# A change to a kernel

A Trainium2 kernel in raw Bass. Each change is traced through the code before it is run; then its result is given, and at the end why.

## The inputs

From the reference program:

~~~python
kernel_name = 'mk_perceiver_d2_seqx_r4_c846f5'
~~~

The reference program's inputs, by name, type and shape:

~~~text
x: float32 [4, 256, 256]
ctx_1024: float32 [4, 4096, 256]
L0_xattn_w_q: float32 [256, 256]
L0_xattn_b_q: float32 [256]
L0_xattn_w_k: float32 [256, 256]
L0_xattn_b_k: float32 [256]
L0_xattn_w_v: float32 [256, 256]
L0_xattn_b_v: float32 [256]
L0_xattn_w_o: float32 [256, 256]
L0_xattn_b_o: float32 [256]
L0_attn_Wqkv_w: float32 [768, 256]
L0_attn_Wqkv_b: float32 [768]
L0_attn_conv_w: float32 [256, 256, 3]
L0_attn_conv_b: float32 [256]
L0_attn_out_w: float32 [256, 256]
L0_attn_out_b: float32 [256]
L0_ffn_Wqkv: float32 [6, 256, 3072]
L0_ffn_q_scale: float32 [6, 64]
L0_ffn_k_scale: float32 [6, 64]
L0_ffn_Wo: float32 [6, 1024, 256]
L0_ffn_ln_g: float32 [6, 256]
L0_ffn_ln_b: float32 [6, 256]
L0_ffn_W1: float32 [6, 256, 1364]
L0_ffn_b1: float32 [6, 1364]
L0_ffn_W2: float32 [6, 682, 256]
L0_ffn_b2: float32 [6, 256]
L1_xattn_Wq: float32 [256, 256]
L1_xattn_Wk: float32 [256, 256]
L1_xattn_Wv: float32 [256, 256]
L1_xattn_Wo: float32 [256, 256]
L1_xattn_bo: float32 [256]
L1_attn_conv_w: float32 [256, 4]
L1_attn_Wq: float32 [256, 128]
L1_attn_Wkg: float32 [256, 128]
L1_attn_Wv: float32 [256, 256]
L1_attn_Wg: float32 [256, 256]
L1_attn_bg: float32 [256]
L1_attn_Wout: float32 [256, 256]
L1_attn_aug_balance: float32 [128]
L1_ffn_gate_w: float32 [64, 256]
L1_ffn_gate_bias: float32 [64]
L1_ffn_w_gate: float32 [64, 256, 128]
L1_ffn_w_up: float32 [64, 256, 128]
L1_ffn_w_down: float32 [64, 128, 256]
~~~

## The kernel

This version passes the check below. Parts that the changes do not touch are left out, as marked.

~~~python
from contextlib import ExitStack
import numpy as np
import concourse.bass as bass
from concourse import mybir
F32 = mybir.dt.float32
F32R = mybir.dt.float32r
ALU = mybir.AluOpType
ACT = mybir.ActivationFunctionType
AX = mybir.AxisListType
P = 128
B, S, D = 4, 256, 256
N = B * S
NT = N // P
KC = D // P
H = 16
SK = 4096
LN_EPS = 1e-5
FIRST_T = NT - 2
NEG = -1e30
class Flow:
    def __init__(self, sem, step):
        self.sem, self.step, self.base, self.n = sem, step, 0, 0
    def one(self):
        self.n += 1
        return self.sem, self.step
class Waits:
    def __init__(self, engine):
        self.engine, self.passed = engine, {}
    def wait_ge(self, flow, n):
        value = flow.base + n * flow.step
        if n > 0 and self.passed.get(flow.sem.name, 0) < value:
            self.engine.wait_ge(flow.sem, value)
            self.passed[flow.sem.name] = value
class Core:
    def __init__(self, nc, ctx):
        self.nc, self.ctx, self.flows = nc, ctx, {}
    def flow(self, name, step=1):
# ... lines 38 to 53 left out
    def __init__(self, c):
        self.c = c
# ... lines 56 to 59 left out
    def act(self, act):
        pass
    def dve(self, dve):
        pass
    def pe(self, pe):
        pass
# ... lines 66 to 70 left out
        for n, (job, steps, late) in enumerate(jobs):
# ... lines 72 to 76 left out
    for job, _, _ in jobs:
# ... lines 78 to 89 left out
def tile_stats(c, dve, on, t, chain, var_ready=None):
# ... lines 91 to 101 left out
def stats_rstd(c, pool, on, var_ready, n=1):
# ... lines 103 to 107 left out
def normalise(c, dve, dst, normed, on=None, rest=None):
# ... lines 109 to 113 left out
def turn_pe(c, pe, on, src, banks, ready, turned, width=D, groups=NT // 4):
    K = width // P
# ... lines 116 to 123 left out
def turn_dve(dve, on, dst, banks, turned, out, groups=NT // 4):
# ... lines 125 to 127 left out
def turn_act(act, on, dst, banks, turned, out, groups=NT // 4):
    for g in range(groups):
        on.wait_ge(turned, KC * g + 2)
        act.activation(dst[:, 1, g * 512:(g + 1) * 512], banks[KC * g + 1][:, :],
                       ACT.Copy).then_inc(*out.one())
class Load(Stage):
    def __init__(self, c, x):
        super().__init__(c)
        self.x_in, self.ident_in = x
        self.loaded, self.chain = c.dma_flow("x_loaded"), c.flow("chain")
        self.ident_loaded = c.dma_flow("ident_loaded")
        self.var_ready, self.half = c.flow("var_ready"), c.flow("half")
# ... lines 140 to 144 left out
    def dve(self, dve):
        self.begin(dve)
        self.finish(dve)
# ... lines 148 to 150 left out
        c, on = self.c, Waits(dve)
# ... lines 152 to 158 left out
        on = Waits(pool)
# ... lines 160 to 164 left out
    def __init__(self, c, out):
        super().__init__(c)
        self.out, self.stored = out, c.dma_flow("stored")
    def sp(self, sp):
        on = Waits(sp)
# ... lines 170 to 173 left out
class Cross(Stage):
    KB = 1024
    CH = 512
    PC = 512
    NKB = SK // KB
    ITEMS = B * NKB
    DH = D // H
    ROWS = 3 * DH
    ALL_ROWS = ROWS + 2
    KEY_PART, QUERY_PART = (0, 1, 0), (0, 0, 1)
    KT = KB // P
    QUADS = H // 4
    SLOTS = QUADS * KT
    VW = DH + 1
# ... lines 188 to 192 left out
    AHEAD = (13, 14)
# ... lines 194 to 197 left out
    def __init__(self, c, name, ctx_t, wq, wk, wv, wo, bq, bk, bv, bo, kscratch, load=None):
# ... lines 199 to 202 left out
        KB, KT, VW, NKB, CH = self.KB, self.KT, self.VW, self.NKB, self.CH
        with ExitStack() as ctx:
            def sb(n, shape, dt=F32):
                return ctx.enter_context(nc.sbuf_tensor(f"{name}_{n}", shape, dt))
# ... lines 207 to 227 left out
            self.xt = sb("xt", [P, KC, N])
# ... lines 229 to 234 left out
        self.banks = [self.units[i // 2][:, i % 2, :] for i in range(4)]
# ... lines 236 to 247 left out
        self.normed, self.turned, self.rest = f("normed"), f("turned"), f("half")
        self.xt_dve, self.xt_act = f("xt_dve"), f("xt_act")
        self.full, self.dve_out, self.act_out = f("xa_full"), f("xa_dve_out"), f("xa_act_out")
        self.k_parts = f("xa_k_parts")
        self.sc_full, self.ex_done, self.pv_done = f("up_full"), f("l_xt"), f("down_full")
# ... lines 253 to 276 left out
        keys = self.keys(0, 0)
# ... lines 278 to 286 left out
        for step in self.keys(0, 1) + [("value", 0, t) for t in range(self.KT // 2)]:
# ... lines 288 to 348 left out
        self.use, self.place_of, self.away, self.before, self.chunk = {}, {}, {}, {}, {}
# ... lines 350 to 352 left out
        self.beside, last = {}, None
        first = [("side", self.side)] + [(f"{n}", self.units[2][:, n, :]) for n in range(2)]
        for step in self.plan:
# ... lines 356 to 416 left out
        x, on, c = self, Waits(sp), self.c
        ins = x.ins
        for step in x.plan:
# ... lines 420 to 503 left out
        x, on, c = self, Waits(pool), self.c
# ... lines 505 to 511 left out
        for step in x.plan:
# ... lines 513 to 552 left out
        x, on = self, Waits(act)
        DH = x.DH
        for step in x.plan:
# ... lines 556 to 639 left out
    def dve(self, dve):
        x, on, c = self, Waits(dve), self.c
        DH, VW, NKB = x.DH, x.VW, x.NKB
        for step in x.plan:
# ... lines 644 to 674 left out
            elif kind == "max":
                t, = a
                i, pair, qt, ch = x.max_of(t)
# ... lines 678 to 702 left out
            elif kind == "combine":
# ... lines 704 to 719 left out
                else:
                    on.wait_ge(x.o_chain, x.o_chain.n)
                    dve.reciprocal(x.rec[:, :, :], x.acc[:, :, :, DH]).then_inc(*x.o_chain.one())
# ... lines 723 to 725 left out
                    dve.tensor_tensor(at4, x.acc[:, :, :, 0:DH],
                                      x.rec[:, :, :].rearrange("p q (h o) -> p q h o", o=1)
                                      .to_broadcast([P, 2, 4, DH]), ALU.mult).then_inc(*x.o_chain.one())
# ... lines 729 to 753 left out
    def pe(self, pe):
        x, on, c = self, Waits(pe), self.c
        KT, NKB = x.KT, x.NKB
        for step in x.plan:
# ... lines 758 to 765 left out
            elif kind == "query":
                b, mt = a
                on.wait_ge(x.xt_dve, b // 2 + 1)
                on.wait_ge(x.xt_act, b // 2 + 1)
# ... lines 770 to 799 left out
            elif kind == "scores":
                n, = a
                quad, kt = divmod(n, KT)
# ... lines 803 to 806 left out
                for pair in range(2):
                    for odd in range(2):
                        rows = slice(64 * odd, 64 * odd + x.ALL_ROWS)
# ... lines 810 to 813 left out
            elif kind == "max":
                t, = a
                i, pair, qt, ch = x.max_of(t)
                b, unit = i // NKB, 2 * i + pair // 4
                on.wait_ge(x.xt_dve, NT // 4)
                on.wait_ge(x.xt_act, NT // 4)
# ... lines 820 to 823 left out
                for odd in range(2):
                    rows = slice(64 * odd, 64 * odd + x.ROWS)
# ... lines 826 to 830 left out
            elif kind == "weigh":
                n, = a
                quad, kt = divmod(n, KT)
                i, g = divmod(quad, 4)
                on.wait_ge(x.ex_done, n + 1)
                on.wait_ge(*x.away["value", i, kt // 2])
# ... lines 837 to 842 left out
                mm.then_inc(*x.pv_done.one())
            elif kind == "gather":
                m, = a
                on.wait_ge(x.o_done, m + 1)
                for q in range(2):
                    tr = pe.transpose(bank[:, q * P:(q + 1) * P], x.o_sb[:, m % 2, q * P:(q + 1) * P],
                                      c.ident[:, :])
                tr.then_inc(*x.full.one())
            elif kind == "max_rows":
                m, = a
                on.wait_ge(x.m_done, 3 * m + 3)
                for q in range(2):
                    tr = pe.transpose(bank[0:8, q * P:(q + 1) * P], x.m_cols[:, m % 2, q, :], c.ident[:, :])
                tr.then_inc(*x.full.one())
            elif kind == "turn_out":
# ... lines 858 to 862 left out
                for k in range(KC):
                    for q in range(2):
                        tr = pe.transpose(bank[:, (2 * k + q) * P:(2 * k + q + 1) * P],
                                          x.att[:, q, k * P:(k + 1) * P], c.ident[:, :])
                tr.then_inc(*x.full.one())
# ... lines 868 to 879 left out
class Attention:
    LAG = 3
    def __init__(self, c, name, ctx, banks, n_pt, at_once, rounds, skip):
        nc = c.nc
        self.c, self.at_once, self.rounds = c, at_once, rounds
        self.s_banks, self.t_banks, self.o_bank = banks
        self.keys, self.first, self.off = (P, 2 * P - skip), (0, skip), (0, P)
        self.place = (0, P + skip)
        self.width, self.n_pt, self.step = sum(self.keys), n_pt, P // at_once
        shared = 2 * P - skip
        self.weighed = ((True, False, slice(0, shared), slice(P, P + shared), 0),
                        (False, True, slice(P, shared), slice(0, P - skip), 1))
        if skip:
            self.weighed += (True, True, slice(shared, 2 * P), slice(P - skip, P), 1),
        self.turned_width = P + shared
        self.p = ctx.enter_context(nc.sbuf_tensor(f"{name}_p", [P, 5, 3 * P], F32))
        self.pt = ctx.enter_context(nc.sbuf_tensor(f"{name}_pt", [P, n_pt, 3 * P - skip], F32))
        self.stat = ctx.enter_context(nc.sbuf_tensor(f"{name}_stat", [P, 5, 4, 2], F32))
        f = c.flow
        self.s_full, self.low_done, self.exp_done = f("at_s_full"), f("at_low_done"), f("at_exp_done")
        self.div_dve, self.div_pool = f("at_div_dve"), f("at_div_pool")
        self.t_full, self.t_out = f("at_t_full"), f("at_t_out")
        self.pv_done, self.o_out = f("at_pv_done"), f("at_o_out")
    def steps(self, n0, heads):
        full = []
        for i in range(len(heads) + self.LAG + 1):
            out = []
            if i < len(heads):
                out.append(("front", n0 + i, *heads[i]))
            if 0 <= i - 1 < len(heads):
                out.append(("divide", n0 + i - 1, *heads[i - 1]))
            if 0 <= i - self.LAG < len(heads):
                if len(full) == self.at_once + 1:
                    out.append(("apply", full[0][0], full[0][1], tuple(h for _, _, h in full[:-1])))
                    full = full[-1:]
                n = n0 + i - self.LAG
                full.append((n, *heads[i - self.LAG]))
                out.append(("turn", n, *heads[i - self.LAG]))
            if i == len(heads) + self.LAG:
                out.append(("apply", full[0][0], full[0][1], tuple(h for _, _, h in full)))
            yield out
    def pe_step(self, pe, on, st, step):
        kind, n, b, h = step
        NS = len(self.s_banks)
        if kind == "front":
            s = self.s_banks[n % NS]
            on.wait_ge(self.low_done, 2 * (n - NS) + 2)
            for q in range(2):
                mm = pe.matmul(s[:, self.off[q]:self.off[q] + self.keys[q]], st.q_of(b, h, q),
                               st.k_of(b, h, self.first[q], self.keys[q]), start=True, stop=True)
            mm.then_inc(*self.s_full.one())
        elif kind == "turn":
            on.wait_ge(self.div_dve, 2 * n + 2)
            on.wait_ge(self.div_pool, n + 1)
            on.wait_ge(self.t_out, n - 1)
            for i in range(3):
                to = (i + 1) % 3 * P
                tr = pe.transpose(self.t_banks[n % 2][:, to:to + P], self.p[:, n % 5, i * P:(i + 1) * P],
                                  self.c.ident[:, :])
            tr.then_inc(*self.t_full.one())
        elif kind == "apply":
            heads, call = h, n // self.at_once
            round_ = call % self.rounds
            on.wait_ge(self.t_out, n + len(heads))
            if round_ == 0:
                on.wait_ge(self.o_out, call // self.rounds)
            for begins, ends, cols, keys, kt in self.weighed:
                for j, head in enumerate(heads):
                    mm = pe.matmul(self.o_bank[self.step * j:self.step * j + self.step, cols],
                                   st.v_of(b, kt, head), self.pt[:, (n + j) % self.n_pt, keys],
                                   start=begins and round_ == 0,
                                   stop=ends and round_ == self.rounds - 1)
            mm.then_inc(*self.pv_done.one())
    def dve_step(self, dve, on, st, step):
        kind, n, b, h = step
        t3 = self.stat[:, n % 5, :, :]
        if kind == "front":
            s = self.s_banks[n % len(self.s_banks)]
            on.wait_ge(self.s_full, n + 1)
            on.wait_ge(self.t_full, n - 4)
            for q in range(2):
                at = slice(self.off[q], self.off[q] + self.keys[q])
                to = slice(self.place[q], self.place[q] + self.keys[q])
                dve.tensor_tensor_reduce(self.p[:, n % 5, to], s[:, at], st.mask[:, at], st.minus_scale(b, h, q),
                                         -NEG, ALU.add, ALU.min,
                                         t3[:, 0, q:q + 1]).then_inc(*self.low_done.one())
        elif kind == "divide":
            on.wait_ge(self.exp_done, 2 * n + 2)
            dve.reciprocal(t3[:, 3, :], t3[:, 2, :]).then_inc(*self.div_dve.one())
            on.wait_ge(self.div_dve, 2 * n + 1)
            sv = self.p[:, n % 5, 0:P]
            dve.tensor_scalar(sv, sv, t3[:, 3, 0:1], None, ALU.mult).then_inc(*self.div_dve.one())
    def pool_step(self, pool, on, st, step):
        kind, n, b, h = step
        if kind == "divide":
            sv = self.p[:, n % 5, self.place[1]:3 * P]
            on.wait_ge(self.div_dve, 2 * n + 1)
            pool.tensor_scalar(sv, sv, self.stat[:, n % 5, 3, 1:2], None,
                               ALU.mult).then_inc(*self.div_pool.one())
    def act_step(self, act, on, st, step):
        kind, n, b, h = step
        t3 = self.stat[:, n % 5, :, :]
        if kind == "front":
            for q in range(2):
                low = self.p[:, n % 5, self.place[q]:self.place[q] + self.keys[q]]
                on.wait_ge(self.low_done, 2 * n + q + 1)
                act.activation(low, low, ACT.Exp, bias=t3[:, 0, q:q + 1], scale=-1.0,
                               accum_out=t3[:, 2, q:q + 1]).then_inc(*self.exp_done.one())
        elif kind == "turn":
            on.wait_ge(self.t_full, n + 1)
            if n >= self.n_pt:
                on.wait_ge(self.pv_done, (n - self.n_pt) // self.at_once + 1)
            act.activation(self.pt[:, n % self.n_pt, :], self.t_banks[n % 2][:, 0:self.turned_width],
                           ACT.Copy).then_inc(*self.t_out.one())
        elif kind == "apply":
            call = n // self.at_once
# ... lines 996 to 1001 stand in the diff
    STRIPS = 4
    SW = P // STRIPS
    DH = D // H
    def __init__(self, c, g, places, results):
# ... lines 1006 to 1011 stand in the diff
                return ctx.enter_context(nc.sbuf_tensor(f"ca_{n}", shape, dt))
            self.wq, self.wk, self.wo = (sb(n, [P, KC, D]) for n in ("wq", "wk", "wo"))
            self.wv = sb("wv", [P, KC, H * SW])
            self.cw = sb("cw", [P, 3, G, D])
            self.cols, self.own = sb("cols", [P, 5, G]), sb("own", [P, 2])
# ... lines 1017 to 1032 stand in the diff
        self.xt_dve, self.xt_act = f("xt_dve"), f("xt_act")
# ... lines 1034 to 1041 stand in the diff
            for half in range(2):
                out += [("q", (gr, half)), ("k", (gr, half))]
# ... lines 1044 to 1067 stand in the diff
        sp.dma_start(self.bv[:, :], g("ca_bv")).then_inc(*self.v_in.one())
        for dst, src in ((self.wq, "ca_wq"), (self.wk, "ca_wk"), (self.wo, "ca_wo")):
            sp.dma_start(dst[:, :, :], g(src).rearrange("(k p) n -> p k n", p=P)).then_inc(*self.w_in.one())
        sp.dma_start(self.cols[:, :, :],
                     g("ca_cols").rearrange("p (a b) -> p a b", a=5)).then_inc(*self.w_in.one())
        for dst, src in ((self.own, "ca_own"), (self.bo, "ca_bo")):
            sp.dma_start(dst[:, :], g(src)).then_inc(*self.w_in.one())
        sp.dma_start(self.cw[:, :, :, :],
                     g("ca_cw").rearrange("t (k p) n -> p t k n", p=P)).then_inc(*self.cw_in.one())
        sp.dma_start(self.mask[:, :], g("causal")).then_inc(*self.mask_in.one())
        self.blank_rows(sp)
    def pool(self, pool):
        on = Waits(pool)
        rstd_rest(self.c, pool, self.rest)
        on.wait_ge(self.normed, NT)
# ... lines 1083 to 1093 stand in the diff
        for e in range(LATER):
            sp.dma_start(self.places[e * CAP:(e + 1) * CAP, :], g("moe_blank")).then_inc(*self.blank.one())
# ... lines 1096 to 1137 stand in the diff
        turn_dve(dve, on, self.xt, self.banks, self.turned, self.xt_dve)
        on.wait_ge(self.v_in, 2)
        for kind, a, n, bank, _, _ in self.projections():
            if n == NT // 2:
                on.wait_ge(self.w_in, 6)
                for t in range(NT):
# ... lines 1144 to 1157 stand in the diff
                dve.tensor_scalar(self.k[:, gr, half * 512:half * 512 + 512], self.banks[bank][:, :],
                                  self.cols[:, 0, gr:gr + 1], None, ALU.add).then_inc(*self.pj_dve.one())
            else:
# ... lines 1161 to 1177 stand in the diff
            dve.tensor_tensor(c.x[:, t, :], c.x[:, t, :], self.banks[6 + t % 2][:, 0:D],
                              ALU.add).then_inc(*self.added.one())
            on.wait_ge(self.added, t + 1)
            tile_stats(c, dve, on, t, self.x_chain, self.var_ready)
        stats_end(c, dve, on, self.x_chain)
    def pe(self, pe):
        c, on = self.c, Waits(pe)
        turn_pe(c, pe, on, self.xn, self.banks, self.normed, self.turned)
        on.wait_ge(self.v_in, 2)
        uses = list(self.projections())
        for kind, a, n, bank, _, _ in uses:
            if kind == "v":
                half = a // 4
            else:
                on.wait_ge(self.w_in, 6)
                gr, half = a
            on.wait_ge(self.xt_dve, half + 1)
            on.wait_ge(self.xt_act, half + 1)
            if n >= 8:
                on.wait_ge(self.pj_dve, uses[n - 8][4])
                on.wait_ge(self.pj_act, uses[n - 8][5])
            for i in range(KC):
                if kind == "v":
                    l, r = self.xt[:, i, a * P:(a + 1) * P], self.wv[:, i, :]
                else:
                    w = self.wq if kind == "q" else self.wk
                    l, r = w[:, i, gr * P:(gr + 1) * P], self.xt[:, i, half * 512:half * 512 + 512]
                mm = pe.matmul(self.banks[bank][:, :], l, r, start=(i == 0), stop=(i == KC - 1))
# ... lines 1206 to 1231 stand in the diff
            for kk in range(self.G):
                mm = pe.matmul(self.banks[6 + t % 2][:, 0:D], self.cc[:, kk, b, 1 + qt * P:1 + (qt + 1) * P],
                               self.wo[:, kk, :], start=(kk == 0), stop=(kk == self.G - 1))
            mm.then_inc(*self.out_full.one())
def conv_attention(c, g, places, results):
    c.run(Conv(c, g, places, results))
    c.begin()
DEPTH = 6
WINDOW = 64
LH = 64
INNER = H * LH
FF = int(D * 4 * 2 / 3)
FC = -(-FF // P)
FFP = FC * P
FW = FC - 1
FT = FF - FW * P
W1 = (2 * FW + 1) * P
class Local(Stage):
    HP = H // 2
# ... lines 1251 to 1272 left out
    def __init__(self, c, g):
        super().__init__(c)
        nc, self.g, HP = c.nc, g, self.HP
        with ExitStack() as ctx:
            def sb(n, shape, dt=F32):
                return ctx.enter_context(nc.sbuf_tensor(f"lt_{n}", shape, dt))
# ... lines 1279 to 1284 left out
            self.mask = sb("mask", [P, 3 * P - WINDOW])
            self.next, self.xt = sb("next", [P, S]), sb("xt", [P, 2, 2, KC, S], F32R)
            self.r_qk = sb("r_qk", [P, 2, INNER])
            self.t_sq, self.t_rot = sb("t_sq", [P, 2, 512]), sb("t_rot", [P, 2, 512])
            self.nrm, self.rq = sb("nrm", [P, 2, 3, H]), sb("rq", [P, 2, 2, H])
            self.q_even, self.q_odd = sb("q_even", [P, 2, HP, S]), sb("q_odd", [P, 2, HP, S])
            self.kt, self.v = sb("kt", [P, 2, HP, S]), sb("v", [P, 2, INNER])
# ... lines 1292 to 1295 left out
            self.banks = [ctx.enter_context(nc.psum_tensor(f"lt_bank{i}", [P, 512], F32)) for i in range(8)]
            self.at = Attention(c, "lt", ctx, (self.banks[0:2], self.banks[2:4], self.banks[4]), 4, 2, 1, WINDOW)
# ... lines 1298 to 1306 left out
        self.zeros, self.p_zero = f("lt_zeros"), f("lt_p_zero")
        self.normed, self.tab_done, self.rest = f("normed"), f("lt_tab_done"), f("half")
# ... lines 1309 to 1319 left out
        self.use = {s: n for n, s in enumerate(banked)}
# ... lines 1321 to 1324 left out
        after, loads, splits, held = (self.gen_full, 0), 0, 0, [0, 0]
# ... lines 1326 to 1338 left out
    def order(self):
# ... lines 1340 to 1352 left out
        for half in range(2):
            put(("load_part", 0, 1, half))
        put(("park",))
        for half in range(2):
# ... lines 1357 to 1375 left out
        for n, half in enumerate(self.FIRST):
# ... lines 1377 to 1382 left out
        heads = self.at.steps(0, [(j, h) for j in range(len(jobs)) for h in range(H)])
# ... lines 1384 to 1386 left out
    def q_of(self, j, h, qt):
        q = self.q_odd if h % 2 else self.q_even
        return q[:, j % 2, h // 2, qt * P:(qt + 1) * P]
    def k_of(self, j, h, first, n):
        return self.kt[:, j % 2, h // 2, first:first + n]
    def v_of(self, j, t, h):
        return self.v[:, t, h * LH:(h + 1) * LH]
    def minus_scale(self, j, h, q):
        return self.rq[:, j % 2, q, h:h + 1]
    def keep(self, act, on, n, j, heads, bank):
        on.wait_ge(self.park_out, B)
        if j:
            on.wait_ge(self.gen_full, self.use["wo", *divmod(j - 1, B), 1] + 1)
        act.activation(self.ot[:, heads[0] // 2, :], bank[:, 0:S], ACT.Copy).then_inc(*self.at.o_out.one())
# ... lines 1401 to 1412 left out
    def sp(self, sp):
        c, g, on, y = self.c, self.g, Waits(sp), self.c.x
        for step in self.plan:
# ... lines 1416 to 1447 left out
            elif kind == "load_back":
                l, n = a
                dst, src = ((self.wo, "lt_wo"), (self.w1, "lt_w1"), (self.w2, "lt_w2"))[n]
                last = (("wo", l - 1, B - 1, 1), ("w1", l - 1, B - 1, FC - 1), ("w2", l - 1, B - 1, 1))[n]
                if l:
                    on.wait_ge(self.gen_full, self.use[last] + 1)
                sp.dma_start(dst[:, :, :],
                             g(src)[l].rearrange("(k p) n -> p k n", p=P)).then_inc(*self.wb_in[n].one())
            elif kind == "load_mask":
                sp.dma_start(self.mask[:, :], g("band")).then_inc(*self.mask_in.one())
# ... lines 1458 to 1474 left out
    def pool(self, pool):
        c, on = self.c, Waits(pool)
        rstd_rest(c, pool, self.rest)
        for step in self.plan:
# ... lines 1479 to 1486 left out
            elif kind == "norm":
# ... lines 1488 to 1494 left out
                if sec == 0:
                    on.wait_ge(self.rnorm, pn + 1)
                    on.wait_ge(self.at.exp_done, 2 * H * (j - 1))
# ... lines 1498 to 1507 left out
    def act(self, act):
        c, on = self.c, Waits(act)
        for b in range(B):
            act.activation(self.stowed_of(b), c.x[:, 2 * b:2 * b + 2, :], ACT.Copy).then_inc(*self.stowed.one())
            if b == 0:
                act.activation(self.next[:, :], c.ident[:, 0:1].to_broadcast([P, S]), ACT.Copy,
                               scale=0.0).then_inc(*self.zeros.one())
                on.wait_ge(self.zeros, 1)
                act.activation(self.next[:, 1:P + 1], c.ident[:, :], ACT.Copy).then_inc(*self.zeros.one())
        for step in self.plan:
# ... lines 1518 to 1526 left out
            elif kind == "clear":
                for q, rows in ((self.q_even, slice(64, 128)), (self.q_odd, slice(0, 64))):
                    act.activation(q[rows, :, :, :].rearrange("p a h s -> p (a h s)"),
                                   c.ident[rows, 0:1].to_broadcast([64, 2 * self.HP * S]), ACT.Copy,
                                   scale=0.0).then_inc(*self.zeros.one())
            elif kind == "split":
                l, sec, half = a
                on.wait_ge(self.wp_in[sec][half], KC * (l + 1))
                if l:
                    last = ("values", l - 1, B - 1, 1, half) if sec == 2 else ("proj", l - 1, B - 1, 1, sec, half)
# ... lines 1537 to 1548 left out
            elif kind == "turn":
                tile, sec, half = a[2:]
                src = bank[:, :].rearrange("p (j t) -> p j t", j=4)
# ... lines 1552 to 1568 left out
            elif kind == "gate":
# ... lines 1570 to 1573 left out
                for m in (mc, mc + 1):
# ... lines 1575 to 1579 left out
                    act.activation(self.gl[units, n % 2, :], self.bank(("w1", l, b, m))[gates, S:2 * S], ACT.Gelu,
                                   bias=self.ffc[gates, l, 1, m:m + 1]).then_inc(*self.gelu_done.one())
    def dve(self, dve):
        c, on, y = self.c, Waits(dve), self.c.x
# ... lines 1584 to 1590 left out
        for step in self.plan:
# ... lines 1592 to 1602 left out
            elif kind == "split":
                l, sec, half = a
                at = slice(half * 512, half * 512 + 512)
                for k, raw in enumerate(self.raw(half)):
                    on.wait_ge(self.w_high, KC * self.split[l, sec, half] - KC + k + 1)
                    low = dve.tensor_tensor(self.wp[:, 1, sec, k, at], raw, self.wp[:, 0, sec, k, at].bitcast(F32),
# ... lines 1609 to 1775 left out
        c, on = self.c, Waits(pe)
        for step in self.plan:
# ... lines 1778 to 1878 left out
class Gated(Stage):
    GROUPS = ((0, 1), (2, 3))
# ... lines 1881 to 1884 left out
            def sb(n, shape, dt=F32):
                return ctx.enter_context(nc.sbuf_tensor(f"gla_{n}", shape, dt))
# ... lines 1887 to 1896 left out
            self.own, self.last, self.past = sb("own", [P, NT, D]), sb("last", [P, NT, D]), sb("past", [P, 12, D])
# ... lines 1898 to 1903 left out
        self.normed, self.turned, self.rest = f("normed"), f("turned"), f("half")
        self.xt_dve, self.xt_act = f("xt_dve"), f("xt_act")
# ... lines 1906 to 1910 left out
        self.sums, self.scaled = f("lt_sum_max"), f("lt_rnorm")
# ... lines 1912 to 1924 left out
        for dst, src in ((self.w_in, "gla_win"), (self.w_out, "gla_wout")):
            sp.dma_start(dst[:, :, :],
                         g(src).rearrange("(k p) n -> p k n", p=P)).then_inc(*self.w_loaded.one())
        for dst, src in ((self.bg, "gla_bg"), (self.aug, "gla_aug")):
            sp.dma_start(dst[:, :], g(src)).then_inc(*self.w_loaded.one())
    def pool(self, pool):
        c, on = self.c, Waits(pool)
# ... lines 1932 to 1947 left out
        on = Waits(act)
        def steps(x, s, n=1):
            return x[:, 2 * s:2 * (s + n), :]
# ... lines 1951 to 1954 left out
        for n, (first, last) in enumerate(self.GROUPS):
# ... lines 1956 to 1995 left out
        c, on = self.c, Waits(dve)
        chain = self.chain
        q, km, kk, eg, t1, t2, o, v = self.q, self.km, self.kk, self.eg, self.t1, self.t2, self.o, self.v
        def linked(flow=chain):
            on.wait_ge(flow, flow.n)
        def steps(x, s, n=1):
            return x[:, 2 * s:2 * (s + n), :]
# ... lines 2003 to 2065 left out
        def spread(s):
            on.wait_ge(self.squared, s + 1)
            dve.tensor_reduce(stats(self.var, s), in_heads(steps(self.sq, s), DV), AX.X,
                              ALU.add).then_inc(*self.var_sum.one())
# ... lines 2070 to 2134 left out
        c, on = self.c, Waits(pe)
# ... lines 2136 to 2190 left out
EXPERTS, GROUPS, TOP_GROUPS, TOP = 64, 8, 4, 8
# ... lines 2192 to 2196 left out
TAKEN = -3e38
# ... lines 2198 to 2202 left out
class Experts(Stage):
    AHEAD = 6
# ... lines 2205 to 2215 left out
            def sb(n, shape, dt=F32):
                return ctx.enter_context(nc.sbuf_tensor(f"moe_{n}", shape, dt))
# ... lines 2218 to 2230 left out
            self.own = sb("own", [P, 2, 8, LATER])
            self.place, self.dest = sb("place", [P, 2, 2, 8], I32), sb("dest", [P, NT, 8], I32)
# ... lines 2233 to 2242 left out
        self.one, self.normed, self.turned = f("moe_one"), f("normed"), f("turned")
        self.rest = f("half")
        self.xt_dve, self.xt_act = f("xt_dve"), f("xt_act")
# ... lines 2246 to 2270 left out
        first = ((("up", u),) for u in range(self.AHEAD))
# ... lines 2272 to 2281 left out
        for step in later:
# ... lines 2283 to 2296 left out
        for n, step in enumerate(downs):
# ... lines 2298 to 2300 left out
        g, on = self.g, Waits(sp)
# ... lines 2302 to 2342 left out
        i, _ = self.slot(e)
# ... lines 2344 to 2349 left out
        for j, src in enumerate(("moe_wg", "moe_wu")):
# ... lines 2351 to 2357 left out
        on = Waits(pool)
        rstd_rest(self.c, pool, self.rest)
        for half in range(2):
# ... lines 2361 to 2396 left out
        (i, _), ip = self.slot(e), e % self.NWP
# ... lines 2398 to 2411 left out
        on = Waits(act)
        turn_act(act, on, self.xt, self.banks, self.turned, self.xt_act)
        for half in range(2):
# ... lines 2415 to 2456 left out
        c, on = self.c, Waits(dve)
# ... lines 2458 to 2641 left out
        c, on = self.c, Waits(pe)
# ... lines 2643 to 2737 left out
def scratch_tensors(nc):
    return {"keys": nc.dram_tensor("keys", (2 * B * (SK // 1024) + 2, 2, P, 1024), F32, kind="Internal").ap(),
            "parked": nc.dram_tensor("parked", (P, NT, D), F32, kind="Internal").ap(),
            "places": nc.dram_tensor("places", (PLACES, ROW), F32, kind="Internal").ap(),
            "results": nc.dram_tensor("results", (8 * N, D), F32, kind="Internal").ap()}
def strip_order():
    group, strip, second, d = np.indices((2, 4, 2, 16))
# ... lines 2745 to 2748 left out
    heads = w.reshape(w.shape[:-1] + (2, 2, 4, 16))
    for second in range(2):
# ... lines 2751 to 2755 left out
    second = np.arange(P) // 16 % 2
# ... lines 2757 to 2759 left out
    columns = [cols(b[D:2 * D][order])]
    for bias in (b[0:D], a["L0_attn_conv_b"]):
# ... lines 2762 to 2776 left out
    both = a["L0_ffn_W1"].reshape(DEPTH, D, 2, FF)
# ... lines 2778 to 2798 left out
    half = np.arange(0, LH, 2, dtype=f)
# ... lines 2800 to 2802 left out
    scale = base[None, :] ** ((t - S // 2) / f(32))[:, None]
# ... lines 2804 to 2828 left out
def build(nc, ins, out, scratch, first=0, last=5):
    with ExitStack() as ctx:
        c = Core(nc, ctx)
        sb = lambda n, shape, dt=F32: ctx.enter_context(nc.sbuf_tensor(n, shape, dt))
# ... lines 2833 to 2835 left out
        c.ident = sb("ident", [P, P])
# ... lines 2837 to 2887 left out
~~~

## The check

Each version is built for the chip and then run in the instruction-level simulator with its race detector on. The run must end, and the outputs must be finite and agree with the reference within bounds. A version can fail by a data race, a semaphore race, a deadlock, NaN or inf, wrong values, a read of memory that it has not written, or a refusal by the build. The simulator fills memory that was never written with NaN and refuses most reads of bytes that still belong to an earlier tile. The race detector takes semaphore waits and drains, with what follows from them, as order. Queue order serves between TensorE's matmuls and transposes, except in the row-tile case below; on another engine it does not order a compute instruction's write after an earlier compute instruction's read, whatever the distance. It also counts as data races, when nothing orders them, two engines on one PSUM bank and 32-partition quadrant, reads included; two matmuls from different row tiles of one tiling mode into one bank and quadrant; and two Pool instructions in which different Q7 cores both read or both write the same 16 partitions, the cores being counted from each operand's start partition. A wait on an engine's compute instruction covers its earlier compute instructions. Most reads of SBUF or PSUM bytes last written under another tensor's name are refused, padding included.

## Change 1, to the kernel above

~~~diff
--- before.py
+++ after.py
@@ -996,6 +996,123 @@
             if call % self.rounds == self.rounds - 1:
                 on.wait_ge(self.pv_done, call + 1)
                 st.keep(act, on, n, b, h, self.o_bank)
+class Strips:
+    NP, NPT = 10, 8
+    def __init__(self, c, ctx, banks):
+        nc = c.nc
+        self.c = c
+        self.s_banks, self.t_banks, self.o_bank, self.r_bank = banks
+        self.p = ctx.enter_context(nc.sbuf_tensor("ca_p", [P, self.NP, 3 * P], F32))
+        self.pt = ctx.enter_context(nc.sbuf_tensor("ca_pt", [P, self.NPT, 3 * P], F32))
+        self.low = ctx.enter_context(nc.sbuf_tensor("ca_low", [P, self.NP, 2], F32))
+        self.sums = ctx.enter_context(nc.sbuf_tensor("ca_sums", [P, 2, 2, 8], F32))
+        self.rec = ctx.enter_context(nc.sbuf_tensor("ca_rec", [P, 16], F32))
+        self.wide = ctx.enter_context(nc.sbuf_tensor("ca_wide", [P, 2, P], F32))
+        f = c.flow
+        self.s_full, self.low_done, self.exp_done = f("at_s_full"), f("at_low_done"), f("at_exp_done")
+        self.t_full, self.t_act, self.t_dve = f("at_t_full"), f("at_t_out"), f("at_div_dve")
+        self.pv_done, self.o_out = f("at_pv_done"), f("at_o_out")
+        self.rec_done, self.rec_full, self.o_scaled = f("at_div_pool"), f("up_full"), f("down_full")
+    def columns(self, q):
+        return slice(q * P, q * P + (q + 1) * P)
+    def pe(self, pe, on, st, first, groups):
+        for i in range(groups + 2):
+            if i < groups:
+                m = first + i
+                on.wait_ge(self.low_done, 8 * m)
+                for q in range(2):
+                    for j in range(4):
+                        mm = pe.matmul(self.s_banks[j][:, self.columns(q)], st.q_of(m, j, q), st.k_of(m, j, q),
+                                       start=True, stop=True)
+                mm.then_inc(*self.s_full.one())
+            if i >= 2:
+                m = first + i - 2
+                on.wait_ge(self.t_act, 2 * m + 2)
+                on.wait_ge(self.t_dve, 2 * m + 2)
+                if m % 2 == 0:
+                    on.wait_ge(self.o_out, m // 2)
+                for cols, keys, kt in ((slice(0, 2 * P), slice(P, 3 * P), 0), (slice(P, 2 * P), slice(0, P), 1)):
+                    for j in range(4):
+                        mm = pe.matmul(self.o_bank[32 * j:32 * j + 32, cols], st.v_of(m, j, kt),
+                                       self.pt[:, (4 * m + j) % self.NPT, keys],
+                                       start=kt == 0 and m % 2 == 0, stop=kt == 1 and m % 2 == 1)
+                mm.then_inc(*self.pv_done.one())
+                if m % 2 == 1:
+                    on.wait_ge(self.rec_done, 2 * (m // 2) + 2)
+                    on.wait_ge(self.o_scaled, m // 2)
+                    for q in range(2):
+                        tr = pe.transpose(self.r_bank[:, q * P:(q + 1) * P], self.wide[:, q, :],
+                                          self.c.ident[:, :])
+                    tr.then_inc(*self.rec_full.one())
+            if 1 <= i <= groups:
+                for n in range(4 * (first + i - 1), 4 * (first + i)):
+                    on.wait_ge(self.exp_done, 2 * n + 2)
+                    on.wait_ge(self.t_dve if n % 2 else self.t_act, n // 2)
+                    for block in range(3):
+                        to = (block + 1) % 3 * P
+                        tr = pe.transpose(self.t_banks[n % 2][:, to:to + P],
+                                          self.p[:, n % self.NP, block * P:(block + 1) * P], self.c.ident[:, :])
+                    tr.then_inc(*self.t_full.one())
+    def dve(self, dve, on, st, first, groups):
+        for i in range(groups + 3):
+            m = first + i - 3
+            if i >= 3 and m % 2 == 1:
+                on.wait_ge(self.rec_full, m // 2 + 1)
+                on.wait_ge(self.o_out, m // 2 + 1)
+                out = st.out_of(m)
+                dve.tensor_tensor(out, out, self.r_bank[:, 0:S], ALU.mult).then_inc(*self.o_scaled.one())
+            m = first + i - 2
+            if 2 <= i < groups + 2 and m % 2 == 1:
+                g = m // 2
+                on.wait_ge(self.exp_done, 16 * g + 16)
+                dve.reciprocal(self.rec[:, :], self.sums[:, g % 2, :, :].rearrange("p q h -> p (q h)")
+                               ).then_inc(*self.rec_done.one())
+                on.wait_ge(self.rec_done, 2 * g + 1)
+                on.wait_ge(self.rec_full, g)
+                dve.tensor_copy(self.wide[:, :, :].rearrange("p q (h d) -> p (q h) d", d=16),
+                                self.rec[:, :].rearrange("p (h o) -> p h o", o=1).to_broadcast([P, 16, 16])
+                                ).then_inc(*self.rec_done.one())
+            for j in range(4):
+                n = 4 * (first + i) + j
+                if i < groups:
+                    on.wait_ge(self.s_full, n // 4 + 1)
+                    on.wait_ge(self.t_full, n - self.NP + 1)
+                    for q in range(2):
+                        at = self.columns(q)
+                        dve.tensor_tensor_reduce(self.p[:, n % self.NP, at], self.s_banks[j][:, at], st.mask[:, at],
+                                                 st.minus_scale, -NEG, ALU.add, ALU.min,
+                                                 self.low[:, n % self.NP, q:q + 1]).then_inc(*self.low_done.one())
+                if 1 <= i <= groups and j % 2 == 1:
+                    n -= 4
+                    on.wait_ge(self.t_full, n + 1)
+                    on.wait_ge(self.pv_done, (n - self.NPT) // 4 + 1)
+                    dve.tensor_copy(self.pt[:, n % self.NPT, :],
+                                    self.t_banks[1][:, 0:3 * P]).then_inc(*self.t_dve.one())
+    def act(self, act, on, st, first, groups):
+        for i in range(groups + 2):
+            for j in range(4):
+                n = 4 * (first + i) + j
+                if i < groups:
+                    g, h = divmod(n, 8)
+                    on.wait_ge(self.rec_done, 2 * (g - 2) + 1)
+                    for q in range(2):
+                        low = self.p[:, n % self.NP, self.columns(q)]
+                        column = 2 * (h % 4) + h // 4
+                        on.wait_ge(self.low_done, 2 * n + q + 1)
+                        act.activation(low, low, ACT.Exp, bias=self.low[:, n % self.NP, q:q + 1], scale=-1.0,
+                                       accum_out=self.sums[:, g % 2, q, column:column + 1]
+                                       ).then_inc(*self.exp_done.one())
+                if 1 <= i <= groups and j % 2 == 0:
+                    n -= 4
+                    on.wait_ge(self.t_full, n + 1)
+                    on.wait_ge(self.pv_done, (n - self.NPT) // 4 + 1)
+                    act.activation(self.pt[:, n % self.NPT, :], self.t_banks[0][:, 0:3 * P],
+                                   ACT.Copy).then_inc(*self.t_act.one())
+                m = first + i - 2
+                if i >= 2 and m % 2 == 1 and j == 1:
+                    on.wait_ge(self.pv_done, m + 1)
+                    st.before_keep(on, m)
+                    act.activation(st.out_of(m), self.o_bank[:, 0:S], ACT.Copy).then_inc(*self.o_out.one())
 class Conv(Stage):
     GH = 8
     G = H // GH
@@ -1006,6 +1123,7 @@
         super().__init__(c)
         nc, self.g, self.places, self.results = c.nc, g, places, results
         self.blank = c.dma_flow("out0")
+        self.minus_scale = -1.0 / float(np.sqrt(self.DH))
         GH, G, SW = self.GH, self.G, self.SW
         with ExitStack() as ctx:
             def sb(n, shape, dt=F32):
@@ -1017,16 +1135,15 @@
             self.bv, self.bo = sb("bv", [P, H * SW]), sb("bo", [P, D])
             self.mask = sb("mask", [P, 3 * P])
             self.xn, self.xt = sb("xn", [P, NT, D]), sb("xt", [P, KC, N])
-            self.q, self.k = sb("q", [P, GH, G, N]), sb("k", [P, G, N])
+            self.q, self.k = sb("q", [P, 2, G, N]), sb("k", [P, G, N])
             self.v = sb("v", [P, NT, H * SW])
             self.cc = sb("cc", [P, G, B, S + 2])
             self.banks = [ctx.enter_context(nc.psum_tensor(f"ca_bank{i}", [P, 512], F32)) for i in range(8)]
             bk = self.banks
-            self.at = Attention(c, "ca", ctx, ((bk[0], bk[1], bk[4]), (bk[2], bk[3]), bk[5]), 6,
-                                self.STRIPS, GH // self.STRIPS, 0)
+            self.at = Strips(c, ctx, ((bk[0], bk[1], bk[4], bk[7]), (bk[2], bk[3]), bk[5], bk[6]))
         f, d = c.flow, c.dma_flow
         self.w_in, self.cw_in, self.mask_in = d("w_in"), d("in0"), d("mask_in")
-        self.zero_pool, self.zero_act = f("ca_zero_pool"), f("ca_zero_act")
+        self.zero_pool = f("ca_zero_pool")
         self.normed, self.turned, self.rest = f("normed"), f("turned"), f("half")
         self.v_in, self.bo_added = d("late_in"), f("chain")
         self.added = f("dve_out")
@@ -1034,8 +1151,7 @@
         self.pj_full, self.pj_dve, self.pj_act = f("ca_pj_full"), f("ca_pj_dve"), f("ca_pj_act")
         self.cv_full, self.cv_dve, self.cv_act = f("ca_cv_full"), f("ca_cv_dve"), f("ca_cv_act")
         self.out_full, self.x_chain, self.var_ready = f("out_full"), f("x_chain"), f("var_ready")
-        heads = [(b, h) for b in range(B) for h in range(H)]
-        self.steps = [sum(self.at.steps(n0, heads), []) for n0 in (0, len(heads))]
+        self.groups = B * H // 4
     def projections(self):
         out = []
         for gr in range(self.G):
@@ -1044,24 +1160,29 @@
         out = [("v", t) for t in range(NT // 2)] + out + [("v", t) for t in range(NT // 2, NT)]
         dve = act = 0
         for n, (kind, a) in enumerate(out):
-            dve += 4 if kind == "q" else 1
-            act += 4 if kind == "q" else 0
+            dve += 1
+            act += kind == "q"
             yield kind, a, n, (n + 4) % 8, dve, act
-    def minus_scale(self, b, h, q):
-        return -1.0 / float(np.sqrt(self.DH))
-    def q_of(self, b, h, qt):
-        gr, j = divmod(h, self.GH)
-        return self.q[:, j, gr, b * S + qt * P:b * S + (qt + 1) * P]
-    def k_of(self, b, h, first, n):
-        return self.k[:, h // self.GH, b * S + first:b * S + first + n]
-    def v_of(self, b, kt, h):
+    def place(self, m):
+        b, rest = divmod(m % self.groups, 4)
+        return (b, *divmod(rest, 2))
+    def q_of(self, m, j, qt):
+        b, gr, second = self.place(m)
+        return self.q[32 * j:32 * j + 32, second, gr, b * S + qt * P:b * S + (qt + 1) * P]
+    def k_of(self, m, j, qt):
+        b, gr, _ = self.place(m)
+        return self.k[32 * j:32 * j + 32, gr, b * S:b * S + (qt + 1) * P]
+    def v_of(self, m, j, kt):
+        b, gr, second = self.place(m)
+        h = self.GH * gr + 4 * second + j
         return self.v[:, 2 * b + kt, self.SW * h:self.SW * (h + 1)]
-    def keep(self, act, on, n, b, heads, bank):
-        on.wait_ge(self.zero_pool, 3)
-        if n >= 64:
+    def out_of(self, m):
+        b, gr, _ = self.place(m)
+        return self.cc[:, gr, b, 1:S + 1]
+    def before_keep(self, on, m):
+        on.wait_ge(self.zero_pool, 2)
+        if m >= self.groups:
             on.wait_ge(self.cv_full, 2 * B)
-        act.activation(self.cc[:, heads[0] // self.GH, b, 1:S + 1], bank[:, 0:S],
-                       ACT.Copy).then_inc(*self.at.o_out.one())
     def sp(self, sp):
         g = self.g
         sp.dma_start(self.wv[:, :, :], g("ca_wv").rearrange("(k p) n -> p k n", p=P)).then_inc(*self.v_in.one())
@@ -1083,11 +1204,6 @@
         for i, b in enumerate((0, S + 1)):
             on.wait_ge(self.zero_pool, i)
             pool.memset(self.cc[:, :, :, b:b + 1], 0.0).then_inc(*self.zero_pool.one())
-        on.wait_ge(self.zero_pool, 2)
-        pool.memset(self.q[:, 0:2, :, :], 0.0).then_inc(*self.zero_pool.one())
-        for steps in self.steps:
-            for step in steps:
-                self.at.pool_step(pool, on, self, step)
         stats_rstd(self.c, pool, on, self.var_ready)
     def blank_rows(self, sp):
         g, on = self.g, Waits(sp)
@@ -1096,42 +1212,26 @@
         for t in range(NT):
             sp.dma_start(self.results[t * N:(t + 1) * N, :], g("moe_zero")).then_inc(*self.blank.one())
         on.wait_ge(self.blank, LATER + NT)
-    def spread(self, h, gr, to, bank, cols, bias):
-        second, j = divmod(h, self.STRIPS)
-        rows = slice(self.SW * j, self.SW * j + self.SW)
-        return (self.q[rows, h, gr, to], self.banks[bank][rows, cols],
-                self.cols[rows, bias + second, gr:gr + 1], self.own[rows, second:second + 1])
+    def spread(self, second, gr, to, bank, cols, bias):
+        return (self.q[:, second, gr, to], self.banks[bank][:, cols],
+                self.cols[:, bias + second, gr:gr + 1], self.own[:, second:second + 1])
     def act(self, act):
         on = Waits(act)
-        for first, last in ((2, 4), (4, 8)):
-            zeros = (self.c.ident[:, :].rearrange("p (o n) -> p o n", o=1)
-                     .to_broadcast([P, (last - first) * self.G * N // P, P]))
-            act.activation(self.q[:, first:last, :, :].rearrange("p h g (a n) -> p (h g a) n", n=P), zeros,
-                           ACT.Copy, scale=0.0).then_inc(*self.zero_act.one())
-            if first == 2:
-                turn_act(act, on, self.xt, self.banks, self.turned, self.xt_act)
+        turn_act(act, on, self.xt, self.banks, self.turned, self.xt_act)
         on.wait_ge(self.w_in, 6)
-        on.wait_ge(self.zero_pool, 3)
-        on.wait_ge(self.zero_act, 2)
         for kind, a, n, bank, _, _ in self.projections():
             if kind == "q":
                 gr, half = a
                 on.wait_ge(self.pj_full, n + 1)
-                for h in (0, 1, 4, 5):
-                    to = slice(half * 512, half * 512 + 512)
-                    o, src, bias, own = self.spread(h, gr, to, bank, slice(0, 512), 1)
-                    act.activation(o, src, ACT.Identity, bias=bias, scale=own).then_inc(*self.pj_act.one())
-        for step in self.steps[0]:
-            self.at.act_step(act, on, self, step)
+                o, src, bias, own = self.spread(0, gr, slice(half * 512, half * 512 + 512), bank, slice(0, 512), 1)
+                act.activation(o, src, ACT.Identity, bias=bias, scale=own).then_inc(*self.pj_act.one())
+        self.at.act(act, on, self, 0, self.groups)
         for gr in range(self.G):
             for b in range(B):
                 on.wait_ge(self.cv_full, B * gr + b + 1)
-                for h in (0, 1, 4, 5):
-                    o, src, bias, own = self.spread(h, gr, slice(b * S, (b + 1) * S), 6 + b % 2,
-                                                    slice(0, S), 3)
-                    act.activation(o, src, ACT.Identity, bias=bias, scale=own).then_inc(*self.cv_act.one())
-        for step in self.steps[1]:
-            self.at.act_step(act, on, self, step)
+                o, src, bias, own = self.spread(0, gr, slice(b * S, (b + 1) * S), 6 + b % 2, slice(0, S), 3)
+                act.activation(o, src, ACT.Identity, bias=bias, scale=own).then_inc(*self.cv_act.one())
+        self.at.act(act, on, self, self.groups, self.groups)
     def dve(self, dve):
         c, on = self.c, Waits(dve)
         normalise(c, dve, self.xn, self.normed, on, self.rest)
@@ -1144,15 +1244,11 @@
                     on.wait_ge(self.normed, t + 1)
                     dve.tensor_tensor(c.x[:, t, :], c.x[:, t, :], self.bo[:, :],
                                       ALU.add).then_inc(*self.bo_added.one())
-                on.wait_ge(self.zero_pool, 3)
-                on.wait_ge(self.zero_act, 2)
             on.wait_ge(self.pj_full, n + 1)
             if kind == "q":
                 gr, half = a
-                for h in (2, 3, 6, 7):
-                    to = slice(half * 512, half * 512 + 512)
-                    o, src, bias, own = self.spread(h, gr, to, bank, slice(0, 512), 1)
-                    dve.tensor_scalar(o, src, own, bias, ALU.mult, ALU.add).then_inc(*self.pj_dve.one())
+                o, src, bias, own = self.spread(1, gr, slice(half * 512, half * 512 + 512), bank, slice(0, 512), 1)
+                dve.tensor_scalar(o, src, own, bias, ALU.mult, ALU.add).then_inc(*self.pj_dve.one())
             elif kind == "k":
                 gr, half = a
                 dve.tensor_scalar(self.k[:, gr, half * 512:half * 512 + 512], self.banks[bank][:, :],
@@ -1161,17 +1257,13 @@
                 dve.tensor_tensor(self.v[:, a, :], self.banks[bank][:, :], self.bv[:, :],
                                   ALU.add).then_inc(*self.pj_dve.one())
         on.wait_ge(self.mask_in, 1)
-        for step in self.steps[0]:
-            self.at.dve_step(dve, on, self, step)
+        self.at.dve(dve, on, self, 0, self.groups)
         for gr in range(self.G):
             for b in range(B):
                 on.wait_ge(self.cv_full, B * gr + b + 1)
-                for h in (2, 3, 6, 7):
-                    o, src, bias, own = self.spread(h, gr, slice(b * S, (b + 1) * S), 6 + b % 2,
-                                                    slice(0, S), 3)
-                    dve.tensor_scalar(o, src, own, bias, ALU.mult, ALU.add).then_inc(*self.cv_dve.one())
-        for step in self.steps[1]:
-            self.at.dve_step(dve, on, self, step)
+                o, src, bias, own = self.spread(1, gr, slice(b * S, (b + 1) * S), 6 + b % 2, slice(0, S), 3)
+                dve.tensor_scalar(o, src, own, bias, ALU.mult, ALU.add).then_inc(*self.cv_dve.one())
+        self.at.dve(dve, on, self, self.groups, self.groups)
         for t in range(NT):
             on.wait_ge(self.out_full, t + 1)
             on.wait_ge(self.bo_added, t + 1)
@@ -1206,26 +1298,24 @@
             mm.then_inc(*self.pj_full.one())
         on.wait_ge(self.pj_dve, uses[-1][4])
         on.wait_ge(self.pj_act, uses[-1][5])
-        for step in self.steps[0]:
-            self.at.pe_step(pe, on, self, step)
-        on.wait_ge(self.at.o_out, self.G * B)
+        self.at.pe(pe, on, self, 0, self.groups)
+        on.wait_ge(self.at.o_scaled, self.G * B)
         on.wait_ge(self.cw_in, 1)
         on.wait_ge(self.zero_pool, 2)
         for gr in range(self.G):
             for b in range(B):
                 n = B * gr + b
-                on.wait_ge(self.cv_dve, 4 * (n - 1))
-                on.wait_ge(self.cv_act, 4 * (n - 1))
+                on.wait_ge(self.cv_dve, n - 1)
+                on.wait_ge(self.cv_act, n - 1)
                 for i in range(3 * self.G):
                     t, kk = divmod(i, self.G)
                     mm = pe.matmul(self.banks[6 + b % 2][:, 0:S], self.cw[:, t, kk, gr * P:(gr + 1) * P],
                                    self.cc[:, kk, b, t:t + S], start=(i == 0), stop=(i == 3 * self.G - 1))
                 mm.then_inc(*self.cv_full.one())
-        on.wait_ge(self.cv_dve, 4 * self.G * B)
-        on.wait_ge(self.cv_act, 4 * self.G * B)
-        for step in self.steps[1]:
-            self.at.pe_step(pe, on, self, step)
-        on.wait_ge(self.at.o_out, 2 * self.G * B)
+        on.wait_ge(self.cv_dve, self.G * B)
+        on.wait_ge(self.cv_act, self.G * B)
+        self.at.pe(pe, on, self, self.groups, self.groups)
+        on.wait_ge(self.at.o_scaled, 2 * self.G * B)
         for t in range(NT):
             b, qt = divmod(t, 2)
             on.wait_ge(self.added, t - 1)
~~~

### Trace

1. The diff, hunk by hunk.
- New class `Strips`: SBUF `ca_p` [128,10,384], `ca_pt` [128,8,384], `ca_low`, `ca_sums`, `ca_rec`, `ca_wide`; flows `s_full`, `low_done`, `exp_done`, `t_full`, `t_act`, `t_dve`, `pv_done`, `o_out`, `rec_done`, `rec_full`, `o_scaled`.
- `minus_scale` becomes a float.
- `self.q` shrinks to [128,2,G,N]. Score banks 0, 1, 4, 7; transpose banks 2, 3; `o_bank` 5; `r_bank` 6. `zero_act` goes.
- `self.groups = B * H // 4` = 16 replaces `self.steps`.
- `projections` counts one `pj_dve` per use and one `pj_act` per "q"; `q_of` and `k_of` take partitions `32 * j:32 * j + 32`; `keep` becomes `out_of` and `before_keep`.
- Pool: the `q` memset and the divide steps go.
- `spread` covers all 128 partitions; ACT writes `second` 0, the zero fills and their waits go.
- DVE: the zero waits go; one `tensor_scalar` writes `second` 1.
- PE: `self.at.pe`, waits on `o_scaled`, `cv_*` counts divided by 4.

2. Removed blocks. With the zero fills go the waits on `zero_pool` 3 and `zero_act` 2. Is `q` fully written without them? ACT writes `self.q[:, 0, gr, to]` and DVE `self.q[:, 1, gr, to]` for both `gr` and both halves: every byte. Pool now increments `zero_pool` twice, and `before_keep` and PE wait for 2. ACT keeps `on.wait_ge(self.w_in, 6)` before reading `cols` and `own`; DVE passes the same wait at n = 4, its first "q" use.

3. Projection counts. The 16 uses are: v at n = 0–3, q and k alternating at n = 4–11, v at n = 12–15, with `bank = (n + 4) % 8`. The "q" uses are n = 4, 6, 8, 10, in banks 0, 2, 4, 6. Totals are `pj_dve` 16 and `pj_act` 4, matching one increment per use and per "q". PE's reuse waits `uses[n - 8][4]`, `[5]` follow the new counts: at n = 12 (bank 0) it needs `pj_dve` 5 and `pj_act` 1, the two readers of n = 4. The bank reuse by PE is ordered.

4. The two readers of a "q" bank. At n = 4 (gr 0, half 0, bank 0):
- PE: `pe.matmul(self.banks[bank][:, :], ...)`, then `mm.then_inc(*self.pj_full.one())`, count 5.
- ACT: `on.wait_ge(self.pj_full, n + 1)`, then `act.activation(o, src, ACT.Identity, bias=bias, scale=own)` with `src = self.banks[0][:, 0:512]`.
- DVE: `on.wait_ge(self.pj_full, n + 1)`, then `dve.tensor_scalar(o, src, own, bias, ALU.mult, ALU.add)` with the same `src`.

In the old `spread`, `rows = slice(self.SW * j, self.SW * j + self.SW)` with SW = 32 and `j = h % 4`. ACT's heads 0, 1, 4, 5 read partitions 0–63 and DVE's heads 2, 3, 6, 7 read 64–127: disjoint quadrants. The new `spread` returns `self.banks[bank][:, cols]`, so both engines read all four quadrants of bank 0.

5. Does any wait order these two reads? ACT's waits up to that point are `turned` (in `turn_act`), `w_in` 6 and `pj_full` 5. `pj_full` 5 follows PE's waits on `xt_dve` and `xt_act`, which cover DVE only up to `turn_dve`, before its projection loop. DVE's waits are `rest`, `turned`, `v_in`, `w_in`, `normed` and `pj_full` up to 5; none names `pj_act`. The first waits on `pj_dve` and `pj_act` are PE's at n ≥ 8, and for these readers at n = 12, after both reads. The Trainium skill's page "PSUM — Partial Sum Buffer" states that a ScalarE read and a VectorE read on one bank and quadrant at once collide, and the check counts such a pair as a data race, reads included. Both full loops are printed in the kernel and the diff. The pair is unordered on every schedule, and recurs at n = 6, 8, 10.

6. Score matmuls. For m = 0: `columns(0)` = 0:128, `columns(1)` = 128:384. `q_of` is [32,128] from partition 32j; `k_of` is [32,128] or [32,256] from the same partition. The start partitions 0, 32, 64, 96 are the row positions that the Trainium skill's page "TensorE: Matmul & The Clock Gate" allows, and 256 columns fit one bank. Row tile j writes `s_banks[j]`, a separate bank each, so no two row tiles share a bank. Reuse: `on.wait_ge(self.low_done, 8 * m)` covers all 8 reduces of group m−1; at m = 16 it needs 128 = 16·8.

7. `p`, `pt` and transpose banks. DVE at n = 10 rewrites slot 0 after `t_full` ≥ 1, the transposes of n = 0, which followed `exp_done` 2. PE at n = 2 (bank 2) waits for `t_act` 1, the copy of n = 0; at n = 3 (bank 3) for `t_dve` 1. ACT reads only bank 2 and DVE only bank 3. The `pt` slot for n = 8 waits for `pv_done` (0 // 4) + 1 = 1, the group that read slot 0. Progress: in DVE trip i = 1 the copy of n = 1 needs `t_full` 2; PE reaches that after the scores of m = 1 (`low_done` 8, done in trip 0) and `exp_done` 4. In trip i = 2, n = 10 needs `t_full` 1 and n = 11 needs 2, both long met. These counts form no cycle.

8. Weighing and scaling. At m = 0 each column tile j starts its own quadrant of bank 5 with `start` at kt = 0 over columns 0:256; later matmuls accumulate there. `o_out` m // 2 guards the restart at even m. `sums` for g is complete after `exp_done` 16g + 16, with `column` taking 0, 2, 4, 6, 1, 3, 5, 7. ACT rewrites slot g % 2 after `rec_done` 2(g − 2) + 1. `wide` is rewritten after `rec_full` g, and `r_bank` after `o_scaled` m // 2. The reciprocal of g rewrites `rec` after the copy of g−1 read it; in the same trip's earlier history DVE passed `rec_full` g (trip of m = 2g − 1 scaling, one trip earlier), which follows `rec_done` 2g. That closes it. Whether the head order of `wide` matches `wv` and `own` depends on host lines left out.

9. Conv phase. PE waits for `o_scaled` 8, the count of odd m in 0–15, before writing banks 6 and 7; that covers DVE's reads of `r_bank` and, in DVE order, of score bank 7. At n = 0 ACT reads `self.banks[6][:, 0:256]` and DVE reads the same slice, each after `cv_full` 1 only. This is the fault of step 5 again, eight more times, met later.

10. Space and operands. `q` drops from 64 KiB to 16 KiB per partition; `p` and `pt` grow by about 10.5 KiB, so the total falls. All PSUM writes are fp32, and each DVE instruction has at most one PSUM input.

11. Weighing up. The printed operands give no ground for a refusal, and the counts close without a hang. The first fault is the ACT and DVE read of bank 0 at projection n = 4, unordered on every schedule and reached before any `Strips` instruction. The conv-phase repeat ranks second; a possible layout error in the values would show only afterwards. The forecast is a data race on a PSUM bank.

Verdict before the run: it fails with a data race (chance of passing: 3 in 100).

### Result

The version failed with a data race.

~~~text
PsumBankConflict: PSUM bank conflict (core 0): Activation READ(ca_bank0) and the earlier DVE READ(ca_bank0) both use PSUM bank 0, partitions 0-31, and nothing orders them: the earlier instruction is DVE instruction #759 and engine Activation is only synchronized with DVE instructions through #745.
Prior Instruction I-14377 : DVE TensorScalarPtr wait:S[ca_pj_full]>=5 out=[dt.float32@ca_q_set+2048:[[4096, 128], [1, 512]]] in=[dt.float32@ca_bank0_set:[[512, 128], [1, 512]], dt.float32@ca_own_set+1:[[2, 128], [1, 1]], dt.float32@ca_cols_set+4:[[10, 128], [1, 1]]] op0=AluOpType.mult reverse0=False op1=AluOpType.add reverse1=False apply_transpose=False is_tensor_scalar_addr=False is_scalar_tensor_tensor=False is_tensor_tensor_scan=False negate_second_output=False  update:S[ca_pj_dve]++1
Current Instruction I-13611 : ACT Activation wait:S[ca_pj_full]>=5 out=[dt.float32@ca_q_set:[[4096, 128], [1, 512]]] in=[dt.float32@ca_bank0_set:[[512, 128], [1, 512]], dt.float32@ca_cols_set+2:[[10, 128], [1, 1]], dt.float32@ca_own_set:[[2, 128], [1, 1]], 0] func=ActivationFunctionType.Identity  update:S[ca_pj_act]++1
~~~

## Trying a fix

Step 5 already found this: Activation I-13611 and DVE I-14377 both read `ca_bank0` after only `ca_pj_full` 5. DVE must wait for ACT's read through `pj_act`, which ACT already increments. Step 9's conv reads of banks 6 and 7 need the same through `cv_act`.

~~~diff
--- before.py
+++ after.py
@@ -1238,5 +1238,5 @@
         turn_dve(dve, on, self.xt, self.banks, self.turned, self.xt_dve)
         on.wait_ge(self.v_in, 2)
-        for kind, a, n, bank, _, _ in self.projections():
+        for kind, a, n, bank, _, act_reads in self.projections():
             if n == NT // 2:
                 on.wait_ge(self.w_in, 6)
@@ -1248,4 +1248,5 @@
             if kind == "q":
                 gr, half = a
+                on.wait_ge(self.pj_act, act_reads)
                 o, src, bias, own = self.spread(1, gr, slice(half * 512, half * 512 + 512), bank, slice(0, 512), 1)
                 dve.tensor_scalar(o, src, own, bias, ALU.mult, ALU.add).then_inc(*self.pj_dve.one())
@@ -1262,4 +1263,5 @@
             for b in range(B):
                 on.wait_ge(self.cv_full, B * gr + b + 1)
+                on.wait_ge(self.cv_act, B * gr + b + 1)
                 o, src, bias, own = self.spread(1, gr, slice(b * S, (b + 1) * S), 6 + b % 2, slice(0, S), 3)
                 dve.tensor_scalar(o, src, own, bias, ALU.mult, ALU.add).then_inc(*self.cv_dve.one())
~~~

DVE waits for `pj_act` 1 to 4 at n = 4, 6, 8, 10, and for `cv_act` 1 to 8 in the conv loop, so each of its reads follows ACT's. ACT waits for nothing from DVE inside either loop that DVE has yet to issue, so no cycle forms. PE's reuse waits still name both readers. The remaining risk is a fault in `Strips`, which has not run yet; its counts close on recount. Chance of passing: 84 in 100.

The patched version passed the check.

The run confirms that the added waits clear the reported conflict and that nothing behind it fails the check; it was not run on a chip. The patch cures the fault. It gives up the overlap of ACT's and DVE's reads of one bank, and keeps all of `Strips`. One reading needs more: ACT does depend on DVE indirectly, since PE's `on.wait_ge(self.cv_dve, n - 1)` precedes `cv_full`, but on earlier reads only, so no cycle forms. The `cv_act` hunk was not tested alone.

## Why change 1 failed

The check's rule decides it: two engines on one PSUM bank and 32-partition quadrant race unless something orders them, reads included. A common wait on the matmul orders neither reader against the other. Before the change the same wait sufficed because `rows` kept ACT and DVE in disjoint quadrants.

A chip would be exposed too (not run): the Trainium skill's page "PSUM — Partial Sum Buffer" states that overlapping ScalarE and VectorE reads of one bank and quadrant raise `PSUM_COLLISION` and mostly return wrong data, while different quadrants ran clean.

The trace in hindsight. Steps 4 and 5 decided it and hold. Step 9's second fault, the shared read of banks 6 and 7, was not reached by the failing run; the patched version orders it with `cv_act`. Step 8 left the head order to unprinted host lines; the patched version leaves `Strips` untouched and passed, which settles that doubt for the simulator.

To carry over. When a change re-divides the evacuation of one PSUM bank between ScalarE and VectorE, list the partitions each engine reads: if they share a 32-partition quadrant, one read must be ordered after the other, by a direct wait or through a chain of waits, since a common wait on the matmul's semaphore orders neither read.
